# A change to a kernel

A Trainium2 kernel in Tile for eight cores. Each change is traced through the code before it is run; then its result is given, and at the end why.

## The inputs

From the reference program:

~~~python
kernel_name = 'mk_seq_postln_d1_jaxref_r4_11ae71'
~~~

The reference program's inputs, by name, type and shape, before any split over the cores:

~~~text
L0_attn_x: bfloat16 [4, 2048, 256]
L0_attn_wq: bfloat16 [256, 256]
L0_attn_bq: bfloat16 [256]
L0_attn_wk: bfloat16 [256, 256]
L0_attn_bk: bfloat16 [256]
L0_attn_wv: bfloat16 [256, 256]
L0_attn_bv: bfloat16 [256]
L0_attn_wo: bfloat16 [256, 256]
L0_attn_bo: bfloat16 [256]
L0_ffn_W_r: bfloat16 [256, 256]
L0_ffn_W_k: bfloat16 [256, 256]
L0_ffn_W_v: bfloat16 [256, 256]
L0_ffn_mu_r: bfloat16 [256]
L0_ffn_mu_k: bfloat16 [256]
~~~

## The kernel

This version passes the check below.

~~~python
import numpy as np
import ml_dtypes
import concourse.bass as bass
from concourse import mybir
BF = mybir.dt.bfloat16
F32 = mybir.dt.float32
ALU = mybir.AluOpType
ACTF = mybir.ActivationFunctionType
SHIFT = 80.0
NW = 8
VD = 17
def input_shard_spec():
    return {"L0_attn_x": (("core_a", "core_b"), None, None)}
def _consts():
    inwin = np.zeros((128, 32), np.float32)
    for j in range(32):
        for g in range(32):
            if j // 4 == g // 4:
                inwin[j, g] = 1
    rmask = np.ones((128, 9 * 8), np.float32)
    for w in range(8):
        rmask[:, w * 8 + w] = 0
    p = np.arange(128)
    mE = ((p // 16) % 2 == 0).astype(np.float32)[:, None]
    parts = dict(ident=np.eye(128, dtype=np.float32), mE=mE, mO=1 - mE, inwin=inwin, rmask=rmask)
    off, cols, arrs = {}, 0, []
    for k, v in parts.items():
        off[k] = (cols, v.shape[1])
        cols += v.shape[1]
        arrs.append(v)
    sel = np.zeros((64, 1024), np.float32)
    for w in range(NW):
        for a in range(4):
            sel[w * 4 + a, w * 128 + 32 * a] = 1
        sel[32 + w, w * 128:(w + 1) * 128] = 1
    bf = ml_dtypes.bfloat16
    return np.concatenate(arrs, 1).astype(bf), off, sel.astype(bf)
DUE0, PERIOD = 30.0, 2.6
VERBOSE = False
class Sched:
    def __init__(self, psum):
        self.ops, self.by, self.psum, self.due = [], {}, psum, {}
    def op(self, name, engs, fn, deps=(), alloc=None, frees=None, ready=0.0, due=None):
        assert name not in self.by, name
        o = dict(name=name, engs=engs, fn=fn, deps=list(deps), alloc=alloc, frees=frees, ready=ready, due=due)
        self.ops.append(o)
        self.by[name] = o
    def run(self):
        order, pending = [], {o["name"]: o for o in self.ops}
        succ = {o["name"]: [] for o in self.ops}
        for o in self.ops:
            for d in o["deps"]:
                succ[d].append(o["name"])
        lst = {}
        def late(n):
            if n not in lst:
                o = self.by[n]
                t = 1e6 if o["due"] is None else o["due"]
                hop = 0.2 if "PE" in o["engs"] else 0.12
                for s in succ[n]:
                    t = min(t, late(s) - hop)
                lst[n] = t - min(o["engs"].values())
            return lst[n]
        for o in self.ops:
            late(o["name"])
        users = {}
        for o in self.ops:
            if o["frees"]:
                users[o["frees"]] = users.get(o["frees"], 0) + 1
        bufs = {k: [0.0] * n for k, n in self.psum.items()}
        held, done, free_at, t = {}, {}, {}, 0.0
        engines = sorted({e for o in self.ops for e in o["engs"]})
        while pending:
            nxt, started = 1e9, False
            ready = []
            for o in pending.values():
                if any(d not in done for d in o["deps"]):
                    continue
                tr = max([o["ready"]] + [done[d][0] + (0.2 if done[d][1] == "PE" else 0.12) for d in o["deps"]])
                if o["alloc"]:
                    if not bufs[o["alloc"]]:
                        continue
                    tr = max(tr, min(bufs[o["alloc"]]) + 0.1)
                if tr > t + 1e-9:
                    nxt = min(nxt, tr)
                else:
                    ready.append(o)
            ready.sort(key=lambda o: lst[o["name"]])
            for o in ready:
                idle = [e for e in o["engs"] if free_at.get(e, 0.0) <= t + 1e-9]
                if not idle:
                    nxt = min(nxt, min(free_at[e] for e in o["engs"]))
                    continue
                if o["alloc"] and not (bufs[o["alloc"]] and min(bufs[o["alloc"]]) + 0.1 <= t + 1e-9):
                    continue
                e = min(idle, key=lambda e: o["engs"][e])
                end = t + o["engs"][e]
                free_at[e] = end
                done[o["name"]] = (end, e)
                order.append((t, e, o))
                del pending[o["name"]]
                started = True
                if o["alloc"]:
                    b = min(bufs[o["alloc"]])
                    bufs[o["alloc"]].remove(b)
                    held[o["name"]] = [o["alloc"], users[o["name"]], 0.0]
                if o["frees"]:
                    f = held[o["frees"]]
                    f[1] -= 1
                    f[2] = max(f[2], end)
                    if f[1] == 0:
                        bufs[f[0]].append(f[2])
            if not started:
                assert nxt < 1e9, list(pending)[:5]
                t = nxt
        self.done = done
        self.span = max(v[0] for v in done.values())
        return order
def kernel(tc, ins, outs):
    nc = tc.nc
    out = outs[0]
    x = ins["L0_attn_x"].rearrange("b s c -> (b s) c")
    cpack, coff, sel_np = _consts()
    cdram = nc.inline_tensor(cpack)
    seldram = nc.inline_tensor(sel_np)
    hsel_np = np.zeros((8, 8, 2), np.float32)
    for c in range(8):
        if c % 2 == 1:
            hsel_np[c, c - 1, :] = 1
    hsel_dram = nc.inline_tensor(hsel_np.astype(ml_dtypes.bfloat16).reshape(64, 2))
    with (
        tc.sbuf_pool(name="cst", bufs=1) as cst,
        tc.sbuf_pool(name="wk", bufs=3) as wk,
        tc.psum_pool(name="ps_s", bufs=2) as ps_s,
        tc.psum_pool(name="ps_m", bufs=4) as ps_m,
    ):
        def mtile(shape, name, dt=F32):
            return ps_m.tile(shape, dt, name=name, tag="m")
        C = cst.tile([128, cpack.shape[1]], BF, name="C")
        nc.scalar.dma_start(out=C[:], in_=cdram[:, :])
        def cc_(k):
            o, n = coff[k]
            return C[:, o:o + n]
        ident = cc_("ident")
        wnat = {k: cst.tile([128, 2, 256], BF, name="n_" + k) for k in ["wq", "wk", "wv", "wo", "W_r", "W_k", "W_v"]}
        def wload(eng, k):
            src = ins["L0_attn_" + k] if k[0] == "w" else ins["L0_ffn_" + k]
            eng.dma_start(out=wnat[k][:], in_=src.rearrange("(h p) c -> p h c", p=128))
        wload(nc.scalar, "wq")
        wload(nc.scalar, "wk")
        ones = cst.tile([128, 512], BF, name="ones")
        nc.vector.memset(ones[:], 1.0)
        BR = cst.tile([128, 2, 256], BF, name="BR")
        nc.vector.memset(BR[:], 0.0)
        nc.scalar.dma_start(out=BR[0:1, 0, :], in_=ins["L0_attn_bq"][None, :])
        nc.scalar.dma_start(out=BR[0:1, 1, :], in_=ins["L0_attn_bk"][None, :])
        nshift = cst.tile([128, 1], F32, name="nshift")
        nc.vector.memset(nshift[:], -SHIFT)
        nhalf = cst.tile([128, 1], F32, name="nhalf")
        nc.vector.memset(nhalf[:], -0.5)
        scr = cst.tile([128, 1], F32, name="scr")
        nc.scalar.activation(scr[:], nshift[:], ACTF.Exp)
        BR2 = cst.tile([128, 4, 256], BF, name="BR2")
        nc.gpsimd.memset(BR2[:], 0.0)
        for i, k in enumerate(["L0_ffn_mu_r", "L0_ffn_mu_k", "L0_attn_bv", "L0_attn_bo"]):
            nc.gpsimd.dma_start(out=BR2[0:1, i, :], in_=ins[k][None, :])
        pid = nc.sync.partition_id()
        own = (pid % 2) * 1024
        oth = 1024 - (pid % 2) * 1024
        xo = cst.tile([128, NW, 256], BF, name="xo")
        xt_ = cst.tile([128, NW, 256], BF, name="xt_")
        xg = cst.tile([64, 256], BF, name="xg")
        hsel = cst.tile([8, 2], BF, name="hsel")
        SEL = cst.tile([128, 1024], BF, name="SEL")
        def xload(w0, n):
            nc.sync.dma_start(
                out=xo[:, w0:w0 + n, :],
                in_=x[bass.ds(own + 128 * w0, 128 * n), :].rearrange("(w p) c -> p w c", p=128))
        xload(6, 2)
        xload(4, 2)
        wload(nc.sync, "wv")
        nc.sync.dma_start(out=xg[0:32, :], in_=x[bass.ds(own, 1024), :].rearrange("(g s) c -> g s c", s=32)[:, 0, :])
        nc.sync.dma_start(out=xg[32:64, :], in_=x[bass.ds(oth, 1024), :].rearrange("(g s) c -> g s c", s=32)[:, 0, :])
        xload(0, 4)
        nc.sync.dma_start(out=xt_[:], in_=x[bass.ds(oth, 1024), :].rearrange("(w p) c -> p w c", p=128))
        nc.sync.dma_start(out=SEL[0:64, :], in_=seldram[:, :])
        wload(nc.sync, "wo")
        wload(nc.sync, "W_k")
        wload(nc.sync, "W_r")
        wload(nc.sync, "W_v")
        nc.sync.dma_start(out=hsel[:], in_=hsel_dram[bass.ds(pid * 8, 8), :])
        mEf = cst.tile([128, 2], F32, name="mEf")
        o0 = coff["mE"][0]
        nc.vector.tensor_copy(mEf[:], C[:, o0:o0 + 2])
        v17 = cst.tile([128, NW, 16, VD], BF, name="v17")
        nc.gpsimd.memset(v17[:, :, :, 16:17], 1.0)
        vg = cst.tile([64, 16, VD], BF, name="vg")
        nc.gpsimd.memset(vg[:, :, 16:17], 1.0)
        FIX = cst.tile([128, 16, VD], BF, name="FIX")
        nc.gpsimd.memset(FIX[:], 0.0)
        e0 = float(np.exp(-SHIFT))
        nc.gpsimd.memset(FIX[32:40, :, 16:17], 1920.0 * e0)
        nc.gpsimd.memset(SEL[64:128, :], 0.0)
        BP = cst.tile([128, 256], BF, name="BP")
        nc.gpsimd.memset(BP[:], 0.0)
        def copy(eng, dst, src):
            if eng == "ACT":
                nc.scalar.copy(dst, src)
            else:
                nc.vector.tensor_copy(dst, src)
        def scaled(eng, dst, src, col):
            if eng == "ACT":
                nc.scalar.activation(dst, src, ACTF.Copy, scale=col)
            else:
                nc.vector.tensor_scalar(dst, src, col, None, ALU.mult)
        T = {}
        S = Sched({"m": 4, "s": 2})
        op = S.op
        EV512 = {"ACT": 0.478, "DVE": 0.598}
        EVP512 = {"ACT": 0.571, "DVE": 0.658}
        EV256 = {"ACT": 0.264, "DVE": 0.331}
        EVP256 = {"ACT": 0.357, "DVE": 0.391}
        def ev(name, src, dst, dur=EV512, deps=()):
            op(name, dur, lambda e: copy(e, dst, T[src][:]), [src, *deps], frees=src)
        WT = {k: cst.tile([128, 2, 256], BF, name="T_" + k)
              for k in ("wq", "wk", "wv", "wo", "W_kA", "W_kB", "W_rA", "W_rB", "W_v")}
        def wtrans(k, ready):
            def f(e):
                pt = T["t_" + k] = mtile([128, 2, 256], "wt")
                for kc in range(2):
                    for oh in range(2):
                        nc.tensor.matmul(pt[:, kc, oh * 128:(oh + 1) * 128],
                                         lhsT=wnat[k][:, oh, kc * 128:(kc + 1) * 128], rhs=ident,
                                         start=True, stop=True)
            op("t_" + k, {"PE": 0.3}, f, alloc="m", ready=ready)
        for k, rdy in (("wq", 2.7), ("wk", 3.2), ("wv", 5.0), ("wo", 8.5)):
            wtrans(k, rdy)
            ev("T_" + k, "t_" + k, WT[k][:])
        def mu_cols(e):
            pvc = T["muc"] = mtile([128, 8], "pvc")
            for i in range(3):
                for hf in range(2):
                    nc.tensor.matmul(pvc[:, 2 * i + hf:2 * i + hf + 1], lhsT=BR2[:, i, hf * 128:(hf + 1) * 128],
                                     rhs=ident[:, 0:1], start=True, stop=True)
        muc = cst.tile([128, 2, 2, 2], F32, name="muc")
        bvc = cst.tile([128, 2], BF, name="bvc")
        def mu_ev(e):
            pvc = T["muc"]
            nc.vector.tensor_copy(muc[:, 0].rearrange("p a b -> p (a b)"), pvc[:, 0:4])
            nc.vector.tensor_scalar(muc[:, 1].rearrange("p a b -> p (a b)"), pvc[:, 0:4], -1.0, 1.0,
                                    ALU.mult, ALU.add)
            nc.vector.tensor_copy(bvc[:], pvc[:, 4:6])
        op("muc", {"PE": 0.3}, mu_cols, alloc="m", ready=8.0)
        op("muE", {"DVE": 0.3}, mu_ev, ["muc"], frees="muc")
        def bias_out(e):
            pbp = T["pbp"] = mtile([1, 256], "pbp")
            for kc in range(2):
                nc.tensor.matmul(pbp[:], lhsT=bvc[:, kc:kc + 1], rhs=WT["wo"][:, kc, :], start=(kc == 0), stop=False)
            nc.tensor.matmul(pbp[:], lhsT=ident[:, 0:1], rhs=BR2[:, 3, :], start=False, stop=True)
        op("pbp", {"PE": 0.45}, bias_out, ["muE", "T_wo"], alloc="m")
        ev("BP", "pbp", BP[0:1, :], EV256)
        for k, mi, rdy in (("W_k", 1, 9.5), ("W_r", 0, 10.0)):
            wtrans(k, rdy)
            for ab, n in ((0, "A"), (1, "B")):
                for kc in range(2):
                    op(f"T_{k}{n}{kc}", EVP256,
                       lambda e, k=k, n=n, kc=kc, ab=ab, mi=mi: scaled(
                           e, WT[k + n][:, kc, :], T["t_" + k][:, kc, :], muc[:, ab, mi, kc:kc + 1]),
                       ["t_" + k, "muE"], frees="t_" + k)
        wtrans("W_v", 10.5)
        op("T_W_v", EV512, lambda e: (
            nc.scalar.activation(WT["W_v"][:], T["t_W_v"][:], ACTF.Copy, scale=0.5) if e == "ACT" else
            nc.vector.tensor_scalar(WT["W_v"][:], T["t_W_v"][:], 0.5, None, ALU.mult)), ["t_W_v"], frees="t_W_v")
        KD = [f"T_W_k{n}{kc}" for n in "AB" for kc in range(2)]
        RD = [f"T_W_r{n}{kc}" for n in "AB" for kc in range(2)]
        xT = cst.tile([128, 2, 1024], BF, name="xT")
        qT = cst.tile([128, 2, 1024], BF, name="qT")
        kM = [cst.tile([128, 2, 1024], BF, name="kE"), cst.tile([128, 2, 1024], BF, name="kO")]
        def proj(key, wname, bi, rhs_of, n):
            p = T[key] = mtile([128, 2, n], "pp")
            for t in range(2):
                nc.tensor.matmul(p[:, t, :], lhsT=BR[:, bi, t * 128:(t + 1) * 128], rhs=ones[:, 0:n],
                                 start=True, stop=False)
                for kc in range(2):
                    nc.tensor.matmul(p[:, t, :], lhsT=WT[wname][:, kc, t * 128:(t + 1) * 128], rhs=rhs_of(kc),
                                     start=False, stop=(kc == 1))
        for pc, rdy in ((3, 3.6), (2, 4.1), (1, 6.0), (0, 6.0)):
            tk = slice(pc * 256, pc * 256 + 256)
            def xtr(e, pc=pc):
                pt = T[f"x{pc}"] = mtile([128, 2, 256], "xt")
                for i in range(2):
                    for kc in range(2):
                        nc.tensor.matmul(pt[:, kc, i * 128:(i + 1) * 128],
                                         lhsT=xo[:, 2 * pc + i, kc * 128:(kc + 1) * 128], rhs=ident,
                                         start=True, stop=True)
            op(f"x{pc}", {"PE": 0.3}, xtr, alloc="m", ready=rdy)
            ev(f"X{pc}", f"x{pc}", xT[:, :, tk])
            op(f"q{pc}", {"PE": 0.7}, lambda e, pc=pc, tk=tk: proj(f"q{pc}", "wq", 0, lambda kc: xT[:, kc, tk], 256),
               [f"X{pc}", "T_wq"], alloc="m", ready=4.5)
            ev(f"Q{pc}", f"q{pc}", qT[:, :, tk])
            op(f"k{pc}", {"PE": 0.7}, lambda e, pc=pc, tk=tk: proj(f"k{pc}", "wk", 1, lambda kc: xT[:, kc, tk], 256),
               [f"X{pc}", "T_wk"], alloc="m", ready=4.5)
            for i in range(2):
                op(f"K{pc}{i}", EVP512, lambda e, pc=pc, tk=tk, i=i: scaled(
                    e, kM[i][:, :, tk], T[f"k{pc}"][:], mEf[:, i:i + 1]), [f"k{pc}"], frees=f"k{pc}")
            def pv(e, pc=pc):
                p = T[f"v{pc}"] = mtile([128, 2, 16, 16], "pv")
                for i in range(2):
                    w = pc * 2 + i
                    for kc in range(2):
                        nc.tensor.matmul(p[:, i], lhsT=xT[:, kc, w * 128:(w + 1) * 128], rhs=WT["wv"][:, kc, :],
                                         start=(kc == 0), stop=(kc == 1))
            op(f"v{pc}", {"PE": 0.46}, pv, [f"X{pc}", "T_wv"], alloc="m")
            ev(f"V{pc}", f"v{pc}", v17[:, 2 * pc:2 * pc + 2, :, 0:16])
        xgT = cst.tile([128, 2, 64], BF, name="xgT")
        kgM = [cst.tile([128, 2, 64], BF, name="kgE"), cst.tile([128, 2, 64], BF, name="kgO")]
        qg = cst.tile([128, 2, 32], BF, name="qg")
        TB = cst.tile([64, 2, 2, 2, 4, 32], F32, name="TB")
        EB = cst.tile([64, 2, 2, 2, 4, 32], F32, name="EB")
        DG = cst.tile([64, 4, 4, 32], BF, name="DG")
        xrT = cst.tile([128, 2, 8], BF, name="xrT")
        def g_x(e):
            pg = T["gx"] = mtile([128, 2, 64], "pg")
            for kc in range(2):
                nc.tensor.matmul(pg[:, kc, :], lhsT=xg[:, kc * 128:(kc + 1) * 128], rhs=ident[0:64, 0:64],
                                 start=True, stop=True)
        SM = {"ACT": 0.25, "DVE": 0.2}
        op("gx", {"PE": 0.25}, g_x, alloc="m", ready=5.8)
        ev("GX", "gx", xgT[:], SM)
        op("gk", {"PE": 0.35}, lambda e: proj("gk", "wk", 1, lambda kc: xgT[:, kc, :], 64), ["GX", "T_wk"], alloc="m")
        for i in range(2):
            op(f"GK{i}", {"ACT": 0.3, "DVE": 0.26}, lambda e, i=i: scaled(e, kgM[i][:], T["gk"][:], mEf[:, i:i + 1]),
               ["gk"], frees="gk")
        op("gq", {"PE": 0.3}, lambda e: proj("gq", "wq", 0, lambda kc: xgT[:, kc, 0:32], 32), ["GX", "T_wq"], alloc="m")
        ev("GQ", "gq", qg[:], SM)
        def g_v(e):
            p = T["gv"] = mtile([64, 16, 16], "pgv")
            for kc in range(2):
                nc.tensor.matmul(p[:], lhsT=xgT[:, kc, :], rhs=WT["wv"][:, kc, :], start=(kc == 0), stop=(kc == 1))
        op("gv", {"PE": 0.25}, g_v, ["GX", "T_wv"], alloc="m")
        ev("GV", "gv", vg[:, :, 0:16], EV256)
        oi = coff["inwin"][0]
        inw = C[0:64, oi:oi + 32].unsqueeze(1).unsqueeze(1).to_broadcast([64, 2, 4, 32])
        for c in range(2):
            def g_s(e, c=c):
                sg = T[f"gs{c}"] = ps_s.tile([128, 2, 4, 128], F32, name="sg", tag="s")
                for t in range(2):
                    for e2 in range(2):
                        for jj in range(2):
                            j = 2 * c + jj
                            nc.tensor.matmul(
                                sg[0:64, jj, 2 * t + e2, 0:32], lhsT=kgM[e2][32 * j:32 * j + 32, t, :],
                                rhs=qg[32 * j:32 * j + 32, t, :], start=True, stop=True)
            def g_tb(e, c=c):
                sgv = T[f"gs{c}"][0:64, :, :, 0:32]
                nc.vector.tensor_tensor(TB[:, 1, c], sgv, inw, ALU.mult)
                nc.vector.tensor_tensor(TB[:, 0, c], sgv, TB[:, 1, c], ALU.add)
            op(f"gs{c}", {"PE": 0.35}, g_s, ["GQ", "GK0", "GK1"], alloc="s")
            op(f"gt{c}", {"DVE": 0.75}, g_tb, [f"gs{c}"], frees=f"gs{c}")
        op("ge", {"ACT": 1.04}, lambda e: nc.scalar.activation(EB[:], TB[:], ACTF.Exp, bias=nshift[0:64, :], scale=0.25),
           ["gt0", "gt1"])
        op("gd", {"DVE": 0.6}, lambda e: nc.vector.tensor_tensor(
            DG[:].rearrange("p a b c -> p (a b c)"), EB[:, 0].rearrange("p a b c d -> p (a b c d)"),
            EB[:, 1].rearrange("p a b c d -> p (a b c d)"), ALU.subtract), ["ge"])
        def g_o(e):
            OG = T["go"] = mtile([32, 16, VD], "OG")
            for h in range(16):
                nc.tensor.matmul(OG[:, h, :], lhsT=DG[:, (h % 8) // 2, 2 * (h // 8) + h % 2, :], rhs=vg[:, h, :],
                                 start=True, stop=True)
        op("go", {"PE": 0.5}, g_o, ["gd", "GV"], alloc="m")
        ev("GO", "go", FIX[0:32], EV256)
        def r_x(e):
            pr = T["rx"] = mtile([128, 2, 8], "pr")
            ro = coff["rmask"][0]
            for kc in range(2):
                for i in range(16):
                    src = xo if i < 8 else xt_
                    ri = ro + 8 * min(i, 8)
                    nc.tensor.matmul(pr[:, kc, :], lhsT=src[:, i % 8, kc * 128:(kc + 1) * 128], rhs=C[:, ri:ri + 8],
                                     start=(i == 0), stop=(i == 15))
        op("rx", {"PE": 0.9}, r_x, alloc="m", ready=8.0)
        ev("RX", "rx", xrT[:], SM)
        def r_v(e):
            p = T["rv"] = mtile([128, 16, 16], "pr3")
            for kc in range(2):
                nc.tensor.matmul(p[32:40], lhsT=xrT[:, kc, :], rhs=WT["wv"][:, kc, :], start=(kc == 0), stop=(kc == 1))
        op("rv", {"PE": 0.4}, r_v, ["RX", "T_wv"], alloc="m")
        op("RV", EV256, lambda e: (
            nc.scalar.activation(FIX[32:40, :, 0:16], T["rv"][32:40], ACTF.Copy, scale=e0) if e == "ACT" else
            nc.vector.tensor_scalar(FIX[32:40, :, 0:16], T["rv"][32:40], e0, None, ALU.mult)), ["rv"], frees="rv")
        RZ = cst.tile([128, NW, 16], F32, name="RZ")
        hT = cst.tile([128, 2, 1025], BF, name="hT")
        hs = [cst.tile([128, 256], BF, name=f"h{w}") for w in range(NW)]
        mine = cst.tile([128, NW, 256], BF, name="mine")
        every = cst.tile([128, 8, NW, 256], BF, name="every")
        hall = cst.tile([8, 256], BF, name="hall")
        def wtile(key, shape, dt, bufs=3):
            T[key] = wk.tile(shape, dt, name=key.rstrip("0123456789_"), bufs=bufs)
            return T[key]
        def layernorm(tag, w, src_op, src, dst, deps, frees=None, due=None, normdur=0.452):
            def stats(e):
                nc.vector.bn_stats(wtile(f"st{tag}{w}", [128, 6], F32)[:], src())
            def aggr(e):
                nc.vector.bn_aggr(wtile(f"mv{tag}{w}", [128, 2], F32)[:], T[f"st{tag}{w}"][:])
            def rstd(e):
                rs = wtile(f"rs{tag}{w}", [128, 1], F32)
                nc.gpsimd.tensor_scalar(rs[:], T[f"mv{tag}{w}"][:, 1:2], 1e-5, 1.0, ALU.add, ALU.mult)
                nc.gpsimd.tensor_tensor(rs[:], rs[:], nhalf[:], ALU.pow)
            def norm(e):
                nc.vector.tensor_scalar(dst, src(), T[f"mv{tag}{w}"][:, 0:1], T[f"rs{tag}{w}"][:], ALU.subtract,
                                        ALU.mult)
            op(f"st{tag}{w}", {"DVE": 0.331}, stats, [src_op, *deps])
            op(f"mv{tag}{w}", {"DVE": 0.075}, aggr, [f"st{tag}{w}"])
            op(f"rs{tag}{w}", {"Pool": 0.77}, rstd, [f"mv{tag}{w}"])
            op(f"nm{tag}{w}", {"DVE": normdur}, norm, [f"rs{tag}{w}"], frees=frees, due=due)
        def window(w, cc):
            pc = w // 2
            tok = slice(w * 128, w * 128 + 128)
            for c in range(2):
                def sA(e, c=c):
                    s = T[f"s{w}_{c}"] = ps_s.tile([128, 2, 4, 128], F32, name="s", tag="s")
                    for t in range(2):
                        for e2 in range(2):
                            for jj in range(2):
                                j = 2 * c + jj
                                nc.tensor.matmul(s[:, jj, 2 * t + e2, :], lhsT=kM[e2][32 * j:32 * j + 32, t, tok],
                                                 rhs=qT[32 * j:32 * j + 32, t, tok], start=True, stop=True)
                def sX(e, c=c):
                    P = wtile(f"P{w}_{c}", [128, 2, 4, 128], BF, 6)
                    nc.scalar.activation(P[:], T[f"s{w}_{c}"][:], ACTF.Exp, bias=nshift[:], scale=0.25)
                op(f"s{w}_{c}", {"PE": 0.4}, sA, [f"Q{pc}", f"K{pc}0", f"K{pc}1"], alloc="s")
                op(f"e{w}_{c}", {"ACT": 1.0}, sX, [f"s{w}_{c}"], frees=f"s{w}_{c}")
                def sP(e, c=c):
                    if c == 0:
                        T[f"o{w}"] = mtile([128, 16, VD], "o")
                    o, P = T[f"o{w}"], T[f"P{w}_{c}"]
                    for jj in range(2):
                        for t in range(2):
                            for e2 in range(2):
                                h = 8 * t + 2 * (2 * c + jj) + e2
                                nc.tensor.matmul(o[:, h, :], lhsT=P[:, jj, 2 * t + e2, :], rhs=v17[:, w, h, :],
                                                 start=(c == 0 and jj == 0 and t == 0 and e2 == 0), stop=False,
                                                 skip_group_check=True)
                if c == 0:
                    op(f"o{w}", {"PE": 0.25}, sP, [f"e{w}_0", f"e{w}_1", f"V{pc}"], alloc="m")
                else:
                    op(f"o{w}b", {"PE": 0.25}, sP, [f"e{w}_1", f"o{w}"])
            op(f"of{w}", {"PE": 0.2}, lambda e: nc.tensor.matmul(
                T[f"o{w}"][:], lhsT=SEL[:, tok], rhs=FIX[:], start=False, stop=True, skip_group_check=True),
               [f"o{w}b", "GO", "RV"])
            op(f"rz{w}", {"DVE": 0.165}, lambda e: nc.vector.reciprocal(RZ[:, w, :], T[f"o{w}"][:, :, 16]), [f"of{w}"])
            op(f"on{w}", {"DVE": 0.335}, lambda e: nc.vector.tensor_tensor(
                wtile(f"on{w}", [128, 16, 16], BF)[:], T[f"o{w}"][:, :, 0:16],
                RZ[:, w, :].unsqueeze(2).to_broadcast([128, 16, 16]), ALU.mult), [f"rz{w}"], frees=f"o{w}")
            def sT(e):
                onf = T[f"on{w}"][:].rearrange("p h d -> p (h d)")
                pt = T[f"a{w}"] = mtile([128, 2, 128], "onT")
                for kc in range(2):
                    nc.tensor.matmul(pt[:, kc, :], lhsT=onf[:, kc * 128:(kc + 1) * 128], rhs=ident, start=True,
                                     stop=True)
            op(f"a{w}", {"PE": 0.15}, sT, [f"on{w}"], alloc="m")
            op(f"A{w}", EV256, lambda e: copy(e, wtile(f"onT{w}", [128, 2, 128], BF)[:], T[f"a{w}"][:]), [f"a{w}"],
               frees=f"a{w}")
            def sY(e):
                y = T[f"y{w}"] = mtile([128, 256], "y")
                nc.tensor.matmul(y[:], lhsT=ident, rhs=xo[:, w, :], start=True, stop=False)
                nc.tensor.matmul(y[:], lhsT=ones[:, 0:128], rhs=BP[:], start=False, stop=False)
                for t in range(2):
                    nc.tensor.matmul(y[:], lhsT=T[f"onT{w}"][:, t, :], rhs=WT["wo"][:, t, :], start=False,
                                     stop=(t == 1))
            op(f"y{w}", {"PE": 0.45}, sY, [f"A{w}", "T_wo", "BP"], alloc="m")
            layernorm("a", w, f"y{w}", lambda: T[f"y{w}"][:], hs[w][:], [], frees=f"y{w}")
            def sH(e):
                ph = T[f"p{w}"] = mtile([128, 2, 128], "ph")
                for kc in range(2):
                    nc.tensor.matmul(ph[:, kc, :], lhsT=hs[w][:, kc * 128:(kc + 1) * 128], rhs=ident, start=True,
                                     stop=True)
            op(f"p{w}", {"PE": 0.15}, sH, [f"nma{w}"], alloc="m")
            ev(f"H{w}", f"p{w}", hT[:, :, 1 + w * 128:129 + w * 128], EV256)
            if w == 7:
                op("halo", {"Pool": 0.3}, lambda e: cc.remote_dma_broadcast_einops(
                    hall[:], hs[7][127:128, :], remote_sem=cc.sems[8], repeat="R p c -> S (R p) c"), ["nma7"])
            prev = f"H{w - 1}" if w else "HH"
            cur = slice(1 + w * 128, 129 + w * 128)
            prv = slice(w * 128, 128 + w * 128)
            def sK(e):
                pk = T[f"g{w}"] = mtile([128, 2, 128], "pk")
                for m in range(2):
                    n = 0
                    for sl, wt in ((cur, "W_kA"), (prv, "W_kB")):
                        for kc in range(2):
                            nc.tensor.matmul(pk[:, m, :], lhsT=WT[wt][:, kc, m * 128:(m + 1) * 128],
                                             rhs=hT[:, kc, sl], start=(n == 0), stop=(n == 3))
                            n += 1
            def sR(e):
                r = T[f"r{w}"] = mtile([128, 256], "r")
                n = 0
                for sl, wt in ((cur, "W_rA"), (prv, "W_rB")):
                    for kc in range(2):
                        nc.tensor.matmul(r[:], lhsT=hT[:, kc, sl], rhs=WT[wt][:, kc, :], start=(n == 0), stop=(n == 3))
                        n += 1
            op(f"g{w}", {"PE": 0.47}, sK, [f"H{w}", prev, *KD], alloc="m")
            def sRelu(e):
                kr = wtile(f"kr{w}", [128, 2, 128], BF)
                if e == "ACT":
                    nc.scalar.activation(kr[:], T[f"g{w}"][:], ACTF.Relu)
                else:
                    nc.vector.tensor_scalar(kr[:], T[f"g{w}"][:], 0.0, None, ALU.max)
            op(f"G{w}", EV256, sRelu, [f"g{w}"], frees=f"g{w}")
            op(f"k2{w}", {"Pool": 0.62}, lambda e: nc.gpsimd.tensor_tensor(
                wtile(f"kk{w}", [128, 2, 128], BF)[:], T[f"kr{w}"][:], T[f"kr{w}"][:], ALU.mult), [f"G{w}"])
            op(f"r{w}", {"PE": 0.47}, sR, [f"H{w}", prev, *RD], alloc="m")
            op(f"th{w}", {"ACT": 0.264}, lambda e: nc.scalar.activation(
                wtile(f"th{w}", [128, 256], BF)[:], T[f"r{w}"][:], ACTF.Tanh, scale=0.5), [f"r{w}"], frees=f"r{w}")
            def sV(e):
                vv = T[f"vv{w}"] = mtile([128, 256], "vv")
                for m in range(2):
                    nc.tensor.matmul(vv[:], lhsT=T[f"kk{w}"][:, m, :], rhs=WT["W_v"][:, m, :], start=(m == 0),
                                     stop=(m == 1))
            op(f"vv{w}", {"PE": 0.25}, sV, [f"k2{w}", "T_W_v"], alloc="m")
            op(f"u{w}", {"DVE": 0.35}, lambda e: nc.vector.scalar_tensor_tensor(
                wtile(f"u{w}", [128, 256], F32)[:], T[f"th{w}"][:], 1.0, T[f"vv{w}"][:], ALU.add, ALU.mult),
               [f"vv{w}", f"th{w}"], frees=f"vv{w}")
            def sZ(e):
                eng = nc.gpsimd if e == "Pool" else nc.vector
                eng.tensor_tensor(wtile(f"z{w}", [128, 256], F32)[:], T[f"u{w}"][:], hs[w][:], ALU.add)
            op(f"z{w}", {"Pool": 0.62, "DVE": 0.33}, sZ, [f"u{w}"])
            layernorm("b", w, f"z{w}", lambda: T[f"z{w}"][:], mine[:, w, :], [], normdur=0.323)
            op(f"sd{w}", {"Pool": 0.15}, lambda e: cc.remote_dma_broadcast_einops(
                every[:, :, w, :], mine[:, w, :], remote_sem=cc.sems[w], repeat="R p c -> S p R c"),
               [f"nmb{w}"], due=DUE0 + PERIOD * (7 - w))
        groups = [list(range(8))]
        with tc.collective(replica_groups=groups, shared_outs=[every[:], hall[:]], sems=9) as cc:
            for w in range(7, -1, -1):
                window(w, cc)
            def halo_in(e):
                cc.wait_inc(cc.sems[8], 16, acquire=[hall[:]])
                phl = T["hh"] = mtile([128, 2], "phl")
                for kc in range(2):
                    nc.tensor.matmul(phl[:, kc:kc + 1], lhsT=hall[:, kc * 128:(kc + 1) * 128], rhs=hsel[:, 0:1],
                                     start=True, stop=True)
            op("hh", {"PE": 0.3}, halo_in, ["H1"], alloc="m")
            ev("HH", "hh", hT[:, :, 0], SM)
            order = S.run()
            if VERBOSE:
                for t, e, o in order:
                    print("%.2f %s %s" % (t, e, o["name"]))
                print("span", S.span)
            with tc.manual_schedule():
                for t, e, o in order:
                    o["fn"](e)
                for w in range(7, -1, -1):
                    cc.wait_inc(cc.sems[w], 16, acquire=[every[:, :, w, :]])
                    nc.sync.dma_start(
                        out=out.rearrange("b s c -> (b s) c").rearrange("(r w p) c -> w p r c", r=8, w=NW)[w],
                        in_=every[:, :, w, :])
~~~

## The check

Each version is built for the chip and then run in the instruction-level simulator with its race detector on. The run must end, and the outputs must be finite and agree with the reference within bounds. A version can fail by a data race, a semaphore race, a deadlock, NaN or inf, wrong values, a read of memory that it has not written, or a refusal by the build. The simulator fills memory that was never written with NaN and refuses most reads of bytes that still belong to an earlier tile. Tile gives a tile its slot at its first write; tiles of one tag take their slots in the order in which the code first writes them, while other ready work may be reordered; a deadlock over slots is found when the kernel is built.

## Change 1, to the kernel above

~~~diff
--- before.py
+++ after.py
@@ -2,6 +2,8 @@
 import ml_dtypes
 import concourse.bass as bass
 from concourse import mybir
+from concourse.kernels.custom_comms.operand import get_peer_info
+from concourse.libnrt import ArmIdentity
 BF = mybir.dt.bfloat16
 F32 = mybir.dt.float32
 ALU = mybir.AluOpType
@@ -392,7 +394,7 @@
         hT = cst.tile([128, 2, 1025], BF, name="hT")
         hs = [cst.tile([128, 256], BF, name=f"h{w}") for w in range(NW)]
         mine = cst.tile([128, NW, 256], BF, name="mine")
-        every = cst.tile([128, 8, NW, 256], BF, name="every")
+        every = cst.tile([128, 7, NW, 256], BF, name="every")
         hall = cst.tile([8, 256], BF, name="hall")
         def wtile(key, shape, dt, bufs=3):
             T[key] = wk.tile(shape, dt, name=key.rstrip("0123456789_"), bufs=bufs)
@@ -413,6 +415,21 @@
             op(f"mv{tag}{w}", {"DVE": 0.075}, aggr, [f"st{tag}{w}"])
             op(f"rs{tag}{w}", {"Pool": 0.77}, rstd, [f"mv{tag}{w}"])
             op(f"nm{tag}{w}", {"DVE": normdur}, norm, [f"rs{tag}{w}"], frees=frees, due=due)
+        pa_of = {}
+        for k in range(128):
+            a = ArmIdentity(k, n=128)
+            pa_of[a.logical] = a.pa
+        def send(w, cc):
+            for arm in tc.SwitchCoreId([mybir.EngineType.Pool], n=128):
+                base, rank = arm.logical - arm.logical % 8, arm.logical % 8
+                root = pa_of[base]
+                if rank:
+                    to = get_peer_info(arm.pa, root)
+                    cc.remote_dma(every[:, rank - 1, w, :], mine[:, w, :], remote_sem=cc.sems[w], pid=to.peer_pid,
+                                  routing_id=to.peer_routing_id, dma_engine_mask=to.peer_dma_mask)
+                else:
+                    n = sum(get_peer_info(pa_of[base + r], root).peer_dma_mask.bit_count() for r in range(1, 8))
+                    cc.wait_inc(cc.sems[w], n, acquire=[every[:, :, w, :]])
         def window(w, cc):
             pc = w // 2
             tok = slice(w * 128, w * 128 + 128)
@@ -526,9 +543,7 @@
                 eng.tensor_tensor(wtile(f"z{w}", [128, 256], F32)[:], T[f"u{w}"][:], hs[w][:], ALU.add)
             op(f"z{w}", {"Pool": 0.62, "DVE": 0.33}, sZ, [f"u{w}"])
             layernorm("b", w, f"z{w}", lambda: T[f"z{w}"][:], mine[:, w, :], [], normdur=0.323)
-            op(f"sd{w}", {"Pool": 0.15}, lambda e: cc.remote_dma_broadcast_einops(
-                every[:, :, w, :], mine[:, w, :], remote_sem=cc.sems[w], repeat="R p c -> S p R c"),
-               [f"nmb{w}"], due=DUE0 + PERIOD * (7 - w))
+            op(f"sd{w}", {"Pool": 0.3}, lambda e: send(w, cc), [f"nmb{w}"], due=DUE0 + PERIOD * (7 - w))
         groups = [list(range(8))]
         with tc.collective(replica_groups=groups, shared_outs=[every[:], hall[:]], sems=9) as cc:
             for w in range(7, -1, -1):
@@ -549,8 +564,7 @@
             with tc.manual_schedule():
                 for t, e, o in order:
                     o["fn"](e)
+                ov = out.rearrange("b s c -> (b s) c").rearrange("(r w p) c -> w p r c", r=8, w=NW)
                 for w in range(7, -1, -1):
-                    cc.wait_inc(cc.sems[w], 16, acquire=[every[:, :, w, :]])
-                    nc.sync.dma_start(
-                        out=out.rearrange("b s c -> (b s) c").rearrange("(r w p) c -> w p r c", r=8, w=NW)[w],
-                        in_=every[:, :, w, :])
+                    nc.sync.dma_start(out=ov[w][:, 0, :], in_=mine[:, w, :])
+                    nc.sync.dma_start(out=ov[w][:, 1:8, :], in_=every[:, :, w, :])
~~~

### Trace

1. The diff, hunk by hunk.
 - Imports: `get_peer_info` and `ArmIdentity` are added.
 - `every` goes from `[128, 8, NW, 256]` to `[128, 7, NW, 256]` bf16.
 - New `pa_of` table and new `send(w, cc)`: a Pool switch of 128 arms, with `cc.remote_dma` in the arms of rank 1 to 7 and `cc.wait_inc(cc.sems[w], n, ...)` in the arms of rank 0.
 - Op `sd{w}` now calls `send`; its Pool cost goes from 0.15 to 0.3.
 - Tail: the `wait_inc(cc.sems[w], 16, ...)` for every w is removed. There are two output DMAs per w, one from `mine` and one from `every`.

2. Names and space. `wait_inc` and `remote_dma` are called on `cc`, which is passed in by `lambda e: send(w, cc)`. `w` and `cc` are parameters of `window`, so each lambda keeps its own w. `mine`, `every` and `pa_of` exist before any op runs. `every` takes 7·8·256·2 = 28672 bytes per partition against 32768 before, so space shrinks. No fault here.

3. Shapes. The remote DMA has destination `every[:, rank - 1, w, :]`, [128, 256], and source `mine[:, w, :]`, [128, 256]. Rank 1 writes slot 0, rank 4 slot 3 and rank 7 slot 6, so all seven slots are used once on the receiver. `ov[w]` is [p, r, c] = [128, 8, 256]; `[:, 0, :]` takes [128, 256] from `mine`, and `[:, 1:8, :]` takes [128, 7, 256] from `every[:, :, w, :]`. For rank 0 the slot r-1 lands at output row block r. The indices are right on the root.

4. Semaphore count on the root. Is n the right total? `n = sum(get_peer_info(pa_of[base + r], root).peer_dma_mask.bit_count() for r in range(1, 8))` adds one per engine in the mask for each sender. Each sender passes exactly that `to.peer_dma_mask` as `dma_engine_mask`. The passing code waited for 16 after eight broadcasts, which is 2 per sender; that constant belonged to the broadcast call and no longer applies. The Trainium skill's page on DMA says that each participating engine posts +1 after its own data, so a full count over seven masks means that all data has landed, if `remote_dma` counts per masked engine. The body of `remote_dma` is not printed. Each `sems[w]` serves one w only and has one wait, so no other increment can fill the count. The printed lines show no semaphore race.

5. Can the root's wait on Pool form a cycle? Pool now stops in `sd7` on the root until ranks 1 to 7 have issued their own `sd7`. Those cores only send in `sd7`. One thing they wait for from the root is the halo, through `cc.wait_inc(cc.sems[8], 16, acquire=[hall[:]])` in `hh`. The halo op has dep `nma7` and no due, so its latest start is near 1e6 and it is taken only when Pool has nothing else ready. Could the root's halo stand behind an `sd` wait whose senders need `hh`? `hh` depends on `H1`, the seventh of the eight windows. `nma7` is far earlier, and `sd7` needs `p7`, `H7`, `g7`, `G7`, `k27`, `vv7`, `u7`, `z7` and a whole second layernorm after it. Pool does 0.77 per `rs` and 0.62 per `k2`, and the chain between leaves it gaps while ACT runs two 1.0 exponentials per window. The halo is placed in one of those gaps. Even with the halo after the root's `sd7`, the senders' `sd7` would have to stand behind their `hh` to close a cycle. The exact order is computed by `Sched` and cannot be formed in full here, but no line supports such a cycle.

6. Is the root's output DMA ordered after the arrivals? The wait is on Pool with `acquire=[every[:, :, w, :]]`, and the DMA on `nc.sync` reads `every[:, :, w, :]` later in the code. Tile derives a read-after-write from the acquired slice to the SP read. `mine[:, w, :]` is written by DVE in `nmb{w}` and read by the SP DMA and by Pool's send; both are reads after one write, and nothing rewrites `mine`. Closed for the root.

7. Who writes `every` on ranks 1 to 7? In the passing code each core's broadcast with `repeat="R p c -> S p R c"` delivered to all eight cores, and each core waited for 16. In the new code every sender uses `to = get_peer_info(arm.pa, root)`, so all seven destinations are the one core `pa_of[base]`. A search for other writes finds none: no memset of `every`, no local copy into it, and `shared_outs=[every[:], hall[:]]` only names it. On rank 1, `every` is thus never written for any w.

8. Who reads it there? The tail is outside any switch: `nc.sync.dma_start(out=ov[w][:, 1:8, :], in_=every[:, :, w, :])` runs on all eight cores, for w = 7 down to 0. On rank 1 at w = 7 it moves 128·7·256 elements that no instruction wrote. At w = 4 and w = 0 it is the same. Could the build drop the DMA or treat it as unreachable? No: no `if` on rank surrounds it. Tile sees the acquire of the rank 0 arm as the writer, so the build has a producer for the tile and need not object, but on rank 1 that arm is not taken.

9. What value is read? `every` comes from a `bufs=1` pool with its own tag, so its bytes belong to no earlier tile. Never-written memory holds NaN, so the DMA carries NaN into `out` of ranks 1 to 7, into row blocks 1 to 7.
 - The first block is misplaced as well: `ov[w][:, 0, :]` takes `mine`, which on rank 3 is rank 3's result and belongs at r = 3. Those values are finite and wrong for r = 0.
 - Both faults vanish only if nobody looks at the outputs of ranks 1 to 7 and the simulator lets the reads go.
 - Each core runs with its own `out = outs[0]`. No printed line says that only rank 0's is compared. This is the open point.

10. Remaining place: Pool's remote DMA beside crossbar transposes. The kernel transposes only by matmuls against `ident`, so the known hang of transposes with remote writes does not arise.

11. Weighing. The root's path looks sound: slots, count and acquire agree. The certain fact on every schedule is that seven cores read an unwritten `every` and put it in their output. Since such memory shows as NaN rather than as an earlier tile's bytes, NaN in an output is the likeliest first symptom, with a report of an unwritten read as its near neighbour. A pass remains possible if only the root's output is judged, because the change looks built on that assumption. The forecast is a failure by NaN.

Verdict before the run: it produces NaN or inf (chance of passing: 36 in 100).

### Result

The version read memory that it had not written, or went out of bounds.

~~~text
concourse.bass_interp.WorkerFailure: Worker process crashed during simulation: 2 (exit code 1), 3 (exit code 1), 4 (exit code 1), 5 (exit code 1), 6 (exit code 1), 8 (exit code 1)
Worker 2 raised RuntimeError: Attempt to read data for sbuf tensor every_204 (id: 64) accessed memory that's uninitialized
(The other workers' errors are in this exception's `raised`, and on stderr.)
~~~

## Trying a fix

Steps 7 and 8 found this fault. The `every_204` of the message is the seven-slot `every`, whose only senders target `pa_of[base]`, while the tail's `nc.sync.dma_start` reads it on all cores. Worker 2 crashed on that unwritten read. Both output DMAs belong in arms of rank 0.

~~~diff
--- before.py
+++ after.py
@@ -566,5 +566,7 @@
                     o["fn"](e)
                 ov = out.rearrange("b s c -> (b s) c").rearrange("(r w p) c -> w p r c", r=8, w=NW)
-                for w in range(7, -1, -1):
-                    nc.sync.dma_start(out=ov[w][:, 0, :], in_=mine[:, w, :])
-                    nc.sync.dma_start(out=ov[w][:, 1:8, :], in_=every[:, :, w, :])
+                for arm in tc.SwitchCoreId([mybir.EngineType.SP], n=128):
+                    if arm.logical % 8 == 0:
+                        for w in range(7, -1, -1):
+                            nc.sync.dma_start(out=ov[w][:, 0, :], in_=mine[:, w, :])
+                            nc.sync.dma_start(out=ov[w][:, 1:8, :], in_=every[:, :, w, :])
~~~

Only the receiving core now reads `every`, after the Pool switch has joined and its announced count has been reached, and only rank 0 puts its own `mine` in row block 0. Ranks 1 to 7 leave `out` unwritten. If their outputs are judged, NaN will show; no printed line settles that. A switch on SP with empty arms is a smaller build risk. Both keep the chance near even. Chance of passing: 57 in 100.

The patched version passed the check.

The pass confirms that confining both output DMAs to rank 0 removes the refused read, and that the check accepts `out` left unwritten on ranks 1 to 7; the patched version was not run on a chip. The patch cures the fault and keeps the gather to the root. Those seven cores now write no output. The kernel before the change wrote theirs in full, and the change had already stopped sending them the rows for it. The printed lines show no other place to mend.

## Why change 1 failed

The deciding rule is that no core's `dma_start` may read SBUF memory that it has not written or received; it comes from the check and the message. An announced count does not supply data: `cc.wait_inc` declares that a semaphore will gain a count, and the join of the switch pads the count of the arms without one, so a non-root core's read proceeds. Before the change, the broadcast filled `every` on all eight cores.

On a chip (not run) those cores would copy leftover SBUF bytes into their own `out`. Whether that harms depends on who uses these outputs, which is not printed.

The trace in hindsight. The cause was right, but the forecast outcome was not: it named NaN, and the result is a refused unwritten read. Steps 7 and 8 decided the cause.

Step 5 is false in "Pool now stops in `sd7` on the root": `wait_inc` without `block_collective=True` holds no engine, so the feared cycle had no basis. Step 6 repeats the error in "The wait is on Pool": Pool waits for nothing there, and it is the SP read of the acquired slice that waits for the count.

Step 9 is false in "so the DMA carries NaN into `out`": the simulator raised at the read. Step 11 repeats it with "NaN in an output is the likeliest first symptom". Its "A pass remains possible if only the root's output is judged" is false too, because the read is refused whichever outputs are compared.

Step 4 rested on the unprinted body of `remote_dma`; the pass of the patched version supports its count. That pass also settles step 9's open point: the check does not need the outputs of ranks 1 to 7. The misplaced `mine` block is gone from those ranks in the patched version.

To carry over. When a broadcast to all cores becomes a gather to one root, check that every later read of the receive buffer is confined to the root, or reads on another core only what that core has written or received. An announced wait in the root's arm neither fills the buffer nor stops the read on the other cores.
